# A change to a kernel

A Trainium2 kernel in raw Bass. Each change is traced through the code before it is run; then its result is given, and at the end why.

## The inputs

From the reference program:

~~~python
kernel_name = 'mk_adj_resnorm_d2_adj_r2_87d675'
~~~

The reference program's inputs, by name, type and shape:

~~~text
x: float32 [8, 1024, 128]
adj: int32 [1024, 1024]
L0_gnn_Wq: float32 [128, 128]
L0_gnn_bq: float32 [128]
L0_gnn_Wk: float32 [128, 128]
L0_gnn_bk: float32 [128]
L0_gnn_Wv: float32 [128, 128]
L0_gnn_bv: float32 [128]
L0_gnn_Wo: float32 [128, 128]
L0_gnn_bo: float32 [128]
L0_gnn_gamma: float32 [128]
L0_gnn_beta: float32 [128]
L1_gnn_W: float32 [128, 128]
L1_gnn_a: float32 [256, 1]
~~~

## The kernel

This version passes the check below. Parts that the changes do not touch are left out, as marked.

~~~python
import math
from contextlib import ExitStack
import numpy as np
import concourse.bass as bass
from concourse import mybir
F32 = mybir.dt.float32
F32R = mybir.dt.float32r
BF16 = mybir.dt.bfloat16
U8 = mybir.dt.uint8
I32 = mybir.dt.int32
ALU = mybir.AluOpType
ACT = mybir.ActivationFunctionType
AX = mybir.AxisListType
P = 128
HEADS = 4
SCORE_CLIP = 10.0
NEG_SLOPE = 0.2
LN_EPS = 1e-5
NEG_BIG = -1e30
def build(nc, x, adj, Wq, bq, Wk, bk, Wv, bv, Wo, bo, gamma, beta, W1, a1, out):
    B, N, F = x.shape
    assert F == P and N % P == 0
    NT = N // P
    DH = F // HEADS
    HALF = 512
    NH = N // HALF
    Q = 4
    NQ = N // Q
    assert NT * Q == DH and NT == 8
    SCALE = 1.0 / math.sqrt(DH)
    LO = float(np.exp(np.float32(-SCORE_CLIP)))
    HI = float(np.exp(np.float32(SCORE_CLIP)))
# ... lines 33 to 39 stand in the diff
        def sem(name):
            return ctx.enter_context(nc.semaphore(name))
        ident = sb("ident", [P, P])
# ... lines 43 to 49 stand in the diff
        bias_col = sb("bias_col", [P, 2])
        rows = sb("rows", [P, 4, F])
        a_sb = sb("a_sb", [P, 2])
        wa = sb("wa", [P, 2])
        eps_col = sb("eps_col", [P, 1])
        clip_t = sb("clip_t", [P, NT, N])
        keep_t = sb("keep_t", [P, NT, N], U8)
        bias_n = sb("bias_n", [P, NT, N], BF16)
        x_sb = sb("x_sb", [P, NT, F])
        xT = sb("xT", [P, N])
        k_st = sb("k_st", [P, HEADS, N], F32R)
        q_st = sb("q_st", [P, HEADS, N], F32R)
        v_sb = sb("v_sb", [P, NT, F])
# ... lines 63 to 71 stand in the diff
        mean = sb("mean", [P, NT])
        f_var = sb("f_var", [P, NT])
        ln_var = sb("ln_var", [P, NT])
        rstd_col = sb("rstd_col", [P, NT])
        sd_col = sb("sd_col", [P, NT, 2])
        row_max = sb("row_max", [P, NT])
        m_col = sb("m_col", [P, NT])
        u_cols = sb("u_cols", [P, 2, NT])
        d_slope = sb("d_slope", [P, NT])
        m_tmp = sb("m_tmp", [P, NT])
        den = sb("den", [P, NT])
        q_hi = u_sb[:, 0, :].bitcast(F32R)
        q_lo = u_sb[:, 1, :].bitcast(F32R)
        k_hi = u_sb[:, 2, :].bitcast(F32R)
        k_lo = u_sb[:, 3, :].bitcast(F32R)
# ... lines 87 to 113 stand in the diff
        wT_ps = sem("wT_ps")
        wT_ready = sem("wT_ready")
        wa_ps = sem("wa_ps")
# ... lines 117 to 124 left out
        lo_ready = sem("lo_ready")
        v_ready = sem("v_ready")
        stacked = sem("stacked")
        scores_ready = sem("scores_ready")
        exp_ready = sem("exp_ready")
        probs_ready = sem("probs_ready")
        u_ready = sem("u_ready")
        u_saved = sem("u_saved")
        sums_done = sem("sums_done")
# ... lines 134 to 139 stand in the diff
        var_ready = sem("var_ready")
        rstd_ready = sem("rstd_ready")
        act_chain = sem("act_chain")
        dve_chain = sem("dve_chain")
        x1_ready = sem("x1_ready")
        x1T_ps = sem("x1T_ps")
        x1T_ready = sem("x1T_ready")
# ... lines 147 to 149 left out
        sd_ready = sem("sd_ready")
        wh_ready = sem("wh_ready")
        m_ready = sem("m_ready")
        mrow_ps = sem("mrow_ps")
        slope_ready = sem("slope_ready")
        shifted = sem("shifted")
        exp1_ready = sem("exp1_ready")
        probs1_ready = sem("probs1_ready")
        h_ps = sem("h_ps")
# ... lines 159 to 169 stand in the diff
            sp.dma_start(u_sb[:].bitcast(I32), adj.rearrange("(t p) c -> p t c", p=P)
                         ).then_inc(adj_loaded, 16)
            for n, w in enumerate((Wq, Wk, Wv, Wo, W1)):
                sp.dma_start(w_nat[:, n, :], w).then_inc(w_loaded, 16)
            for n, b in enumerate((bq, bk)):
# ... lines 175 to 192 left out
            def batch(i, last):
                if not last:
                    sp.wait_ge(xb_ready, i * 2 + 2)
                    sp.dma_start(x_sb[:], x[bass.ds(i + 1, 1)].rearrange("a (t p) f -> p (a t) f", p=P)
                                 ).then_inc(x_loaded, 16)
                    stack(i + 1)
                sp.wait_ge(out_ready, i + 1)
                sp.dma_start(out[bass.ds(i, 1)].rearrange("a (t p) f -> p (a t) f", p=P),
                             out_sb.rearrange("p (t f) -> p t f", f=F)).then_inc(out_stored, 16)
            stack(0)
            with sp.Fori(0, B - 1) as i:
                batch(i, False)
            batch(B - 1, True)
            sp.wait_ge(out_stored, 16 * B + 16)
        @block.gpsimd
# ... lines 208 to 214 stand in the diff
            pool.memset(eps_col[:], LN_EPS).then_inc(consts, 1)
            pool.wait_ge(memsets, 5)
            pool.memset(one_hot[:, DH - 1:DH], 1.0).then_inc(consts, 1)
# ... lines 218 to 224 stand in the diff
            for h in range(HEADS):
                pool.wait_ge(consts, 6 + h)
                pool.memset(quad_first[h * DH:h * DH + 1, :], 1.0).then_inc(consts, 1)
# ... lines 228 to 234 stand in the diff
                                       ).then_inc(xb_ready, 1)
            with pool.Fori(0, B) as i:
                batch(i)
# ... lines 238 to 252 stand in the diff
                act.activation(xT[:], ps[0][:], ACT.Copy).then_inc(xT_ready, 1)
            def high_parts(i):
                act.wait_ge(q_ps, i + 1)
# ... lines 256 to 289 stand in the diff
                def exp1(t):
                    act.wait_ge(shifted, i * NT + t + 1)
                    act.activation(e_sb[:, t % E_SLOTS, :], e_sb[:, t % E_SLOTS, :], ACT.Exp
                                   ).then_inc(exp1_ready, 1)
                for t in range(NT):
                    if t >= E_SLOTS:
                        act.wait_ge(probs1_ready, i * NT + t - E_SLOTS + 1)
                    act.activation(e_sb[:, t % E_SLOTS, :], ps[0][:], ACT.Identity,
                                   bias=d_slope[:, t:t + 1]).then_inc(slope_ready, 1)
# ... lines 299 to 315 stand in the diff
            pe.wait_ge(w_loaded, 12 * 16)
            for n in range(5):
                mm = pe.transpose(ps_u[:, n * F:(n + 1) * F], w_nat[:, n, :], ident[:])
            mm.then_inc(wT_ps, 1)
            for t in range(NT):
# ... lines 321 to 323 left out
                for m in range(2):
                    dst = ps[m][:].bitcast(BF16)
# ... lines 326 to 334 left out
            def queries_keys(i):
# ... lines 336 to 338 left out
                mm.then_inc(xT_ps, 1)
                pe.wait_ge(xT_ready, i + 1)
                for n, (dst, done) in enumerate(((ps[1], q_ps), (ps[0], k_ps))):
                    for half in range(NH):
                        s = slice(half * HALF, (half + 1) * HALF)
                        mm = pe.matmul(dst[:, s], w_t[:, n, :], xT[:, s], start=True, stop=True)
                    mm.then_inc(done, 1)
            def values(i):
                for t in range(NT):
# ... lines 348 to 381 stand in the diff
                            mm = pe.matmul(ps_sum[h * DH:(h + 1) * DH, 0:NQ],
                                           one_hot[:, DH - 1 - k:2 * DH - 1 - k],
# ... lines 384 to 431 stand in the diff
                    mm = pe.matmul(ps[1][:, t * P:(t + 1) * P], x1T[:, t * P:(t + 1) * P], w_nat[:, 4, :],
                                   start=True, stop=True)
# ... lines 434 to 478 stand in the diff
            dve.wait_ge(adj_loaded, 16)
            for t in range(NT):
                a_t = u_sb[:, t, :].bitcast(I32)
# ... lines 482 to 491 left out
                for m, dst, a, b, op1 in ((0, clip_t, HI, LO, ALU.max), (1, keep_t, 255.0, 0.0, ALU.add)):
                    dve.tensor_scalar(dst[:, :, q],
                                      ps[m][:].bitcast(BF16)[:, 0:N].rearrange("p (c q) -> p c q", q=P),
                                      a, b, ALU.mult, op1).then_inc(adj_used, 1)
            dve.wait_ge(wa_ps, 1)
            dve.tensor_copy(wa[:], ps_small[:, 0:2]).then_inc(wa_ready, 1)
            def low_parts(i):
                for n, (src, hi, lo) in enumerate(((ps[1], q_hi, q_lo), (ps[0], k_hi, k_lo))):
                    dve.wait_ge(hi_ready, i * 2 + n + 1)
                    dve.scalar_tensor_tensor(out=lo, in0=src[:], scalar=bias_col[:, n:n + 1],
                                             in1=hi.bitcast(F32), op0=ALU.add, op1=ALU.subtract
                                             ).then_inc(lo_ready, 1)
            def values(i):
# ... lines 505 to 598 stand in the diff
                def mask1(t):
                    dve.wait_ge(exp1_ready, i * NT + t + 1)
                    dve.tensor_tensor(p_sb[:, t, :], e_sb[:, t % E_SLOTS, :], keep_t[:, t, :], ALU.min
                                      ).then_inc(probs1_ready, 1)
                for t in range(NT):
                    dve.wait_ge(slope_ready, i * NT + t + 1)
                    dve.scalar_tensor_tensor(out=e_sb[:, t % E_SLOTS, :], in0=ps[1][:],
                                             scalar=sd_col[:, t, 1:2], in1=e_sb[:, t % E_SLOTS, :],
                                             op0=ALU.add, op1=ALU.max).then_inc(shifted, 1)
# ... lines 608 to 635 stand in the diff
    import numpy as _np
    import concourse.bacc as _bacc
# ... lines 638 to 641 left out
    for name in _INS:
        a = _np.ascontiguousarray(inputs[name])
        arrays[f"in_{name}"] = a
        args.append(nc.dram_tensor(f"in_{name}", a.shape, _mybir.dt.from_np(a.dtype),
                                   kind="ExternalInput").ap())
    shape = tuple(inputs["x"].shape)
    args.append(nc.dram_tensor("out_dram", shape, _mybir.dt.from_np(_np.dtype("float32")),
# ... lines 649 to 652 left out
~~~

## The check

Each version is built for the chip and then run in the instruction-level simulator with its race detector on. The run must end, and the outputs must be finite and agree with the reference within bounds. A version can fail by a data race, a semaphore race, a deadlock, NaN or inf, wrong values, a read of memory that it has not written, or a refusal by the build. The simulator fills memory that was never written with NaN and refuses most reads of bytes that still belong to an earlier tile. The race detector takes semaphore waits and drains, with what follows from them, as order. Queue order serves between TensorE's matmuls and transposes, except in the row-tile case below; on another engine it does not order a compute instruction's write after an earlier compute instruction's read, whatever the distance. It also counts as data races, when nothing orders them, two engines on one PSUM bank and 32-partition quadrant, reads included; two matmuls from different row tiles of one tiling mode into one bank and quadrant; and two Pool instructions in which different Q7 cores both read or both write the same 16 partitions, the cores being counted from each operand's start partition. A wait on an engine's compute instruction covers its earlier compute instructions. Most reads of SBUF or PSUM bytes last written under another tensor's name are refused, padding included.

## Change 1, to the kernel above

~~~diff
--- before.py
+++ after.py
@@ -33,7 +33,11 @@
     E_SLOTS = 3
     LAG = 2
     P_SLOTS = 2 * HEADS
+    SEL_ROWS = NT * Q * P // N
+    EARLY = 4
     STACKS = 8 * HEADS
+    GROUPS = ((0, 1), (2, 3), (4, 5), (6, 7))
+    last_of = {g[-1]: n for n, g in enumerate(GROUPS)}
     with ExitStack() as ctx:
         def sb(name, shape, dt=F32):
             return ctx.enter_context(nc.sbuf_tensor(name, shape, dt))
@@ -43,7 +47,7 @@
         ident_bf = sb("ident_bf", [P, P], BF16)
         ones32 = sb("ones32", [P, DH])
         one_hot = sb("one_hot", [P, 2 * DH - 1])
-        sel = sb("sel", [P, NT * Q, P], BF16)
+        sel = sb("sel", [P, NT * Q, P], F32R)
         quad_first = sb("quad_first", [P, 1])
         w_nat = sb("w_nat", [P, 5, F])
         w_t = sb("w_t", [P, 5, F])
@@ -63,9 +67,7 @@
         e_sb = sb("e_sb", [P, E_SLOTS, N])
         p_sb = sb("p_sb", [P, P_SLOTS, N])
         u_sb = sb("u_sb", [P, NT, N])
-        r_sb = sb("r_sb", [P, NQ])
-        r_rest = sb("r_rest", [P, 2, NQ])
-        r_part = sb("r_part", [P, 3, NQ], BF16)
+        r_part = sb("r_part", [P, 2, NQ], F32R)
         x1 = sb("x1", [P, NT, F])
         stats = sb("stats", [P, NT, 6])
         halves = sb("halves", [P, 4, NT])
@@ -87,27 +89,29 @@
         adj_bf = [p_sb[:, n, 0:N // 2].bitcast(BF16) for n in range(2)]
         x1T = u_sb[:, 4, :]
         wh = u_sb[:, 5, :]
-        ctxT = p_sb[:, 0, :]
+        r_sb = e_sb[:, 0, 0:NQ]
+        parts = [p_sb[:, n, :] for n in (0, 6, 7, 0)]
         y0 = p_sb[:, 1, :]
         xb = p_sb[:, 2, :]
         z0 = p_sb[:, 3, :]
         x_beta = p_sb[:, 4, :]
         g0 = p_sb[:, 5, :]
-        hT = e_sb[:, 0, :]
-        den_sb = e_sb[:, 1, :]
-        h1 = p_sb[:, 0, :]
-        h_neg = p_sb[:, 1, :]
-        h_exp = p_sb[:, 2, :]
-        z1 = p_sb[:, 3, :]
-        out_sb = u_sb[:, 5, :]
+        hT = u_sb[:, 4, :]
+        h_exp = u_sb[:, 5, :]
+        h1 = u_sb[:, 6, :]
+        den_sb = u_sb[:, 7, :]
+        z1 = u_sb[:, 7, :]
+        out_sb = u_sb[:, 7, :]
         ps = [ctx.enter_context(nc.psum_tensor(f"ps{n}", [P, N], F32)) for n in range(2)]
         ps_u = ctx.enter_context(nc.psum_tensor("ps_u", [P, N], F32))
-        ps_sum = ctx.enter_context(nc.psum_tensor("ps_sum", [P, HALF], F32))
-        ps_small = ctx.enter_context(nc.psum_tensor("ps_small", [P, HALF], F32))
+        ps_rest = ctx.enter_context(nc.psum_tensor("ps_rest", [P, N], F32))
+        ps_sum = ps_rest[:, 0:HALF]
+        ps_small = ps_rest[:, HALF:N]
         w_loaded = sem("w_loaded")
         adj_loaded = sem("adj_loaded")
         memsets = sem("memsets")
         consts = sem("consts")
+        sel_ready = sem("sel_ready")
         adj_cmp = sem("adj_cmp")
         adj_ps = sem("adj_ps")
         adj_used = sem("adj_used")
@@ -134,6 +138,7 @@
         r_split = sem("r_split")
         r_ps = sem("r_ps")
         u_scaled = sem("u_scaled")
+        projected = sem("projected")
         added = sem("added")
         o_ps = sem("o_ps")
         xb_ready = sem("xb_ready")
@@ -159,11 +164,20 @@
         hT_ready = sem("hT_ready")
         den_ready = sem("den_ready")
         hp_ps = sem("hp_ps")
-        neg_ready = sem("neg_ready")
+        den_inv = sem("den_inv")
+        h1_ready = sem("h1_ready")
         elu_exp = sem("elu_exp")
         out_ready = sem("out_ready")
         out_stored = sem("out_stored")
+        ADDS = sum(len(g) - 1 for g in GROUPS) + 1
         DVE_CHAIN = 24
+        ACT_CHAIN = 4
+        def adds_before(j):
+            return sum(1 for g in GROUPS for c in g[1:] if c < j)
+        TAIL_PE = {5: "turn"}
+        TAIL_ACT = {3: "save", 5: "divide", 7: "elu", 17: "rstd"}
+        TAIL_DVE = {3: "den", 4: "inverse", 7: "residual", 9: "elu", 11: "stats0", 13: "stats1",
+                    15: "variance", 19: "out0", 21: "out1"}
         block = ctx.enter_context(nc.Block())
         @block.sync
         def _(sp):
@@ -208,7 +222,7 @@
         def _(pool):
             pool.memset(ident[:], 0.0).then_inc(memsets, 1)
             pool.memset(ident_bf[:], 0.0).then_inc(memsets, 1)
-            pool.memset(sel[:], 0.0).then_inc(memsets, 1)
+            pool.memset(p_sb[:, 2:2 + SEL_ROWS, :], 0.0).then_inc(memsets, 1)
             pool.memset(quad_first[:], 0.0).then_inc(memsets, 1)
             pool.memset(one_hot[:], 0.0).then_inc(memsets, 1)
             pool.memset(ones32[:], 1.0).then_inc(consts, 1)
@@ -218,7 +232,7 @@
             for m in (ident, ident_bf):
                 pool.affine_select(out=m[:], in_=m[:], compare_op=ALU.not_equal, fill=1.0, base=0,
                                    pattern=[[-1, P]], channel_multiplier=1).then_inc(consts, 1)
-            sel_v = sel[:].rearrange("p k (h d) -> p k h d", h=HEADS)
+            sel_v = p_sb[:, 2:2 + SEL_ROWS, :].rearrange("p a (k h d) -> p (a k) h d", h=HEADS, d=DH)
             pool.affine_select(out=sel_v, in_=sel_v, compare_op=ALU.not_equal, fill=1.0, base=0,
                                pattern=[[-1, NT * Q], [-DH, HEADS], [0, DH]], channel_multiplier=1
                                ).then_inc(consts, 1)
@@ -228,7 +242,7 @@
             pool.wait_ge(w_loaded, 12 * 16)
             def batch(i):
                 pool.wait_ge(x_loaded, i * 16 + 16)
-                pool.wait_ge(sums_done, i * NT + NT)
+                pool.wait_ge(u_ready, (i + 1) * NT * NH)
                 for dst, row in ((xb, 1), (x_beta, 3)):
                     pool.tensor_tensor(dst.rearrange("p (t f) -> p t f", f=F), x_sb[:],
                                        rows[:, row:row + 1, :].broadcast_to([P, NT, F]), ALU.add
@@ -238,15 +252,19 @@
         @block.scalar
         def _(act):
             act.preload_act_table_set("natural_log_exp_and_others")
+            act.wait_ge(consts, 10)
+            act.activation(sel[:].rearrange("p k m -> p (k m)"),
+                           p_sb[:, 2:2 + SEL_ROWS, :].rearrange("p a c -> p (a c)"), ACT.Copy
+                           ).then_inc(sel_ready, 1)
             act.wait_ge(wT_ps, 1)
             act.activation(w_t[:, 0:4, :].rearrange("p a f -> p (a f)"), ps_u[:, 0:4 * F], ACT.Copy
                            ).then_inc(wT_ready, 1)
             act.activation(w_t[:, 4, :], ps_u[:, 4 * F:5 * F], ACT.Copy).then_inc(wT_ready, 1)
-            def rstd_of(i, k):
+            def rstd_of(i, k, step):
                 act.wait_ge(var_ready, i * 3 + k + 1)
                 act.activation(ln_var[:], f_var[:], ACT.Ln, bias=eps_col[:], scale=1.0 / F
                                ).then_inc(act_chain, 1)
-                act.wait_ge(act_chain, i * 3 + k + 1)
+                act.wait_ge(act_chain, i * ACT_CHAIN + step)
                 act.activation(rstd_col[:], ln_var[:], ACT.Exp, scale=-0.5).then_inc(rstd_ready, 1)
             def save_xT(i):
                 act.wait_ge(xT_ps, i + 1)
@@ -256,34 +274,47 @@
                 act.activation(q_hi, ps[1][:], ACT.Identity, bias=bias_col[:, 0:1]).then_inc(hi_ready, 1)
                 act.wait_ge(k_ps, i + 1)
                 act.activation(k_hi, ps[0][:], ACT.Identity, bias=bias_col[:, 1:2]).then_inc(hi_ready, 1)
-            def batch(i, last):
+            def first_layer(i, tail):
                 def save_u(j, half):
                     act.wait_ge(u_ready, i * NT * NH + j * NH + half + 1)
-                    if j == 0 and half == 0:
-                        act.wait_ge(stacked, i * STACKS * 16 + STACKS * 16)
-                        act.wait_ge(out_stored, i * 16 + 16)
+                    if half == 0:
+                        if j == 0:
+                            act.wait_ge(stacked, i * STACKS * 16 + STACKS * 16)
+                        elif j == 5 and tail:
+                            act.wait_ge(out_ready, i)
+                        elif j == NT - 1:
+                            act.wait_ge(out_stored, i * 16 + 16)
                     act.activation(u_sb[:, j, half * HALF:(half + 1) * HALF],
                                    ps_u[:, half * HALF:(half + 1) * HALF], ACT.Copy).then_inc(u_saved, 1)
+                for g in range(NT * HEADS):
+                    act.wait_ge(scores_ready, i * NT * HEADS + g + 1)
+                    if g >= E_SLOTS:
+                        act.wait_ge(probs_ready, i * NT * HEADS + g - E_SLOTS + 1)
+                    elif tail:
+                        act.wait_ge(probs1_ready, i * NT - (NT - 1 - g) % E_SLOTS)
+                    act.activation(e_sb[:, g % E_SLOTS, :], ps[g % 2][:], ACT.Exp, scale=SCALE
+                                   ).then_inc(exp_ready, 1)
+                    if tail and g in TAIL_ACT:
+                        second_end(i - 1, TAIL_ACT[g])
+                    j, half = divmod(g - 2 * HEADS - LAG + 1, HEADS)
+                    if j >= 0 and half < NH:
+                        save_u(j, half)
+                saved = max(0, NT * HEADS - 2 * HEADS - LAG + 1)
                 for j in range(NT):
-                    for h in range(HEADS):
-                        g = j * HEADS + h
-                        act.wait_ge(scores_ready, i * NT * HEADS + g + 1)
-                        if g >= E_SLOTS:
-                            act.wait_ge(probs_ready, i * NT * HEADS + g - E_SLOTS + 1)
-                        act.activation(e_sb[:, g % E_SLOTS, :], ps[g % 2][:], ACT.Exp, scale=SCALE
-                                       ).then_inc(exp_ready, 1)
-                        if j and h >= 2:
-                            save_u(j - 1, h - 2)
-                save_u(NT - 1, 0)
-                save_u(NT - 1, 1)
+                    for half in range(NH):
+                        if j * HEADS + half >= saved:
+                            save_u(j, half)
+            def layers(i, last):
                 if not last:
                     save_xT(i + 1)
-                rstd_of(i, 0)
+                rstd_of(i, 0, 1)
                 if not last:
                     high_parts(i + 1)
-                rstd_of(i, 1)
-                act.wait_ge(x1T_ps, i + 1)
-                act.activation(x1T, ps_u[:], ACT.Copy).then_inc(x1T_ready, 1)
+                rstd_of(i, 1, 2)
+                for half in range(NH):
+                    s = slice(half * HALF, (half + 1) * HALF)
+                    act.wait_ge(x1T_ps, i * 2 + half + 1)
+                    act.activation(x1T[:, s], ps_u[:, s], ACT.Copy).then_inc(x1T_ready, 1)
                 act.wait_ge(wh_ps, i + 1)
                 act.activation(wh, ps[1][:], ACT.Copy).then_inc(wh_ready, 1)
                 act.wait_ge(mrow_ps, i * 2 + 1)
@@ -299,17 +330,33 @@
                     if t:
                         exp1(t - 1)
                 exp1(NT - 1)
-                act.wait_ge(h_ps, i + 1)
-                act.wait_ge(probs1_ready, i * NT + NT)
-                act.activation(hT, ps_u[:], ACT.Copy).then_inc(hT_ready, 1)
-                act.wait_ge(neg_ready, i + 1)
-                act.activation(h_exp, h_neg, ACT.Exp).then_inc(elu_exp, 1)
-                rstd_of(i, 2)
+            def second_end(i, step):
+                if step == "save":
+                    act.wait_ge(h_ps, i * 2 + 2)
+                    act.activation(hT, ps_u[:], ACT.Copy).then_inc(hT_ready, 1)
+                elif step == "divide":
+                    act.wait_ge(hp_ps, i + 1)
+                    act.wait_ge(den_inv, i + 1)
+                    for t in range(NT):
+                        ins = act.activation(h1[:, t * P:(t + 1) * P], ps_u[:, t * P:(t + 1) * P],
+                                             ACT.Identity, scale=den[:, t:t + 1])
+                    ins.then_inc(h1_ready, 1)
+                elif step == "elu":
+                    act.wait_ge(h1_ready, i + 1)
+                    act.activation(h_exp, h1, ACT.Relu, scale=-1.0).then_inc(act_chain, 1)
+                    act.wait_ge(act_chain, i * ACT_CHAIN + 3)
+                    act.activation(h_exp, h_exp, ACT.Exp, scale=-1.0).then_inc(elu_exp, 1)
+                elif step == "rstd":
+                    rstd_of(i, 2, 4)
             save_xT(0)
             high_parts(0)
+            first_layer(0, False)
             with act.Fori(0, B - 1) as i:
-                batch(i, False)
-            batch(B - 1, True)
+                layers(i, False)
+                first_layer(i + 1, True)
+            layers(B - 1, True)
+            for step in TAIL_ACT.values():
+                second_end(B - 1, step)
         @block.tensor
         def _(pe):
             pe.wait_ge(consts, 10)
@@ -348,34 +395,42 @@
                     mm = pe.matmul(ps_u[:, t * P:(t + 1) * P], xT[:, t * P:(t + 1) * P], w_t[:, 2, :],
                                    start=True, stop=True)
                 mm.then_inc(v_ps, 1)
-            def batch(i, last):
-                def scores(j, h):
-                    g = j * HEADS + h
-                    if g < 2:
+            def scores(i, j, h, tail):
+                g = j * HEADS + h
+                if g == 0:
+                    if tail:
+                        pe.wait_ge(slope_ready, i * NT)
+                    else:
                         pe.wait_ge(lo_ready, i * 2 + 2)
-                        pe.wait_ge(stacked, i * STACKS * 16 + STACKS * 16)
-                    else:
-                        pe.wait_ge(exp_ready, i * NT * HEADS + g - 1)
-                    for half in range(NH):
-                        s = slice(half * HALF, (half + 1) * HALF)
-                        mm = pe.matmul(ps[g % 2][:, s], k_st[:, h, j * P:(j + 1) * P], q_st[:, h, s],
-                                       start=True, stop=True)
-                    mm.then_inc(scores_ready, 1)
+                    pe.wait_ge(stacked, i * STACKS * 16 + STACKS * 16)
+                elif g == 1:
+                    if tail:
+                        pe.wait_ge(shifted, i * NT)
+                else:
+                    pe.wait_ge(exp_ready, i * NT * HEADS + g - 1)
+                for half in range(NH):
+                    s = slice(half * HALF, (half + 1) * HALF)
+                    mm = pe.matmul(ps[g % 2][:, s], k_st[:, h, j * P:(j + 1) * P], q_st[:, h, s],
+                                   start=True, stop=True)
+                mm.then_inc(scores_ready, 1)
+            def first_layer(i, tail):
                 def probs(j, h):
                     return p_sb[:, (j * HEADS + h) % P_SLOTS, :]
                 def times_v(j, half):
-                    if half == 0:
-                        pe.wait_ge(probs_ready, i * NT * HEADS + (j + 1) * HEADS)
                     if j:
                         pe.wait_ge(u_saved, i * NT * NH + (j - 1) * NH + half + 1)
-                    else:
+                    elif half == 0:
                         pe.wait_ge(v_ready, i + 1)
+                        if tail:
+                            pe.wait_ge(h1_ready, i)
                     s = slice(half * HALF, (half + 1) * HALF)
                     for h in range(HEADS):
                         d = slice(h * DH, (h + 1) * DH)
                         mm = pe.matmul(ps_u[d, s], v_sb[:, j, d], probs(j, h)[:, s], start=True, stop=True)
                     mm.then_inc(u_ready, 1)
                 def sums(j, quarters):
+                    if quarters[0] == 0:
+                        pe.wait_ge(probs_ready, i * NT * HEADS + (j + 1) * HEADS)
                     for c in quarters:
                         k = j * Q + c
                         for h in range(HEADS):
@@ -384,48 +439,67 @@
                                            probs(j, h)[:, c * NQ:(c + 1) * NQ],
                                            start=(k == 0), stop=(k == NT * Q - 1),
                                            skip_group_check=True)
-                    if c == Q - 1:
+                    if k == NT * Q - 1:
                         mm.then_inc(sums_done, 1)
-                for g in range(NT * HEADS + HEADS + LAG):
+                for g in range(EARLY if tail else 0, NT * HEADS + HEADS + LAG):
                     if g < NT * HEADS:
-                        scores(g // HEADS, g % HEADS)
+                        scores(i, g // HEADS, g % HEADS, tail)
+                    if tail and g in TAIL_PE:
+                        second_end(i - 1)
                     j, piece = divmod(g - HEADS - LAG, HEADS)
                     if j >= 0 and piece < 2:
-                        times_v(j, piece)
+                        sums(j, (2 * piece, 2 * piece + 1))
                     elif j >= 0:
-                        sums(j, (2 * piece - 4, 2 * piece - 3))
+                        times_v(j, piece - 2)
+            def layers(i, last):
+                def project(n, half):
+                    j = GROUPS[n][-1]
+                    final = n == len(GROUPS) - 1
+                    if half == 0 and n == 0:
+                        pe.wait_ge(u_saved, (i + 1) * NT * NH)
+                    if half == 0 or final:
+                        pe.wait_ge(added, i * ADDS + adds_before(j + 1) + (half if final else 0))
+                    for t in range(half * NT // 2, (half + 1) * NT // 2):
+                        mm = pe.matmul(ps_u[:, t * P:(t + 1) * P], parts[n][:, t * P:(t + 1) * P],
+                                       w_t[:, 3, :], start=(n == 0), stop=final, skip_group_check=True)
+                    if n == 0 and half == 1:
+                        mm.then_inc(projected, 1)
+                    if final:
+                        mm.then_inc(o_ps, 1)
                 pe.wait_ge(r_split, i + 1)
+                pe.wait_ge(sel_ready, 1)
                 pe.wait_ge(exp_ready, (i + 1) * NT * HEADS)
+                todo = []
                 for j in range(NT):
                     if j >= 2:
                         pe.wait_ge(u_scaled, i * NT + j - 1)
                     for c in range(Q):
-                        for n in range(3):
+                        for n in range(2):
                             mm = pe.matmul(ps[j % 2][:, c * NQ:(c + 1) * NQ], sel[:, j * Q + c, :],
-                                           r_part[:, n, :], start=(n == 0), stop=(n == 2))
+                                           r_part[:, n, :], start=(n == 0), stop=(n == 1))
                     mm.then_inc(r_ps, 1)
-                pe.wait_ge(added, (i + 1) * (NT - 1))
-                pe.wait_ge(u_saved, (i + 1) * NT * NH)
-                for t in range(NT):
-                    mm = pe.matmul(ps_u[:, t * P:(t + 1) * P], ctxT[:, t * P:(t + 1) * P], w_t[:, 3, :],
-                                   start=True, stop=True)
-                mm.then_inc(o_ps, 1)
+                    for n, half in ((n, half) for n in range(len(GROUPS) - 1) for half in range(2)):
+                        if j == min(GROUPS[n][-1] + 2 + half, NT - 1):
+                            project(n, half)
+                project(len(GROUPS) - 1, 0)
+                project(len(GROUPS) - 1, 1)
                 if not last:
                     queries_keys(i + 1)
-                pe.wait_ge(x1_ready, i + 1)
-                for t in range(NT):
-                    mm = pe.transpose(ps_u[:, t * P:(t + 1) * P], x1[:, t, :], ident[:])
-                mm.then_inc(x1T_ps, 1)
-                pe.wait_ge(x1T_ready, i + 1)
-                if not last:
-                    pe.wait_ge(lo_ready, i * 2 + 4)
                 for half in range(NH):
+                    pe.wait_ge(x1_ready, i * 2 + half + 1)
+                    for t in range(half * NT // 2, (half + 1) * NT // 2):
+                        mm = pe.transpose(ps_u[:, t * P:(t + 1) * P], x1[:, t, :], ident[:])
+                    mm.then_inc(x1T_ps, 1)
+                for half in range(NH):
+                    pe.wait_ge(x1T_ready, i * 2 + half + 1)
                     s = slice(half * HALF, (half + 1) * HALF)
-                    mm = pe.matmul(ps[0][:, s], wa[:, 1:2].broadcast_to([P, P]), x1T[:, s],
+                    mm = pe.matmul(ps_rest[:, s], wa[:, 1:2].broadcast_to([P, P]), x1T[:, s],
                                    start=True, stop=True)
                 mm.then_inc(drow_ps, 1)
-                for t in range(NT):
-                    mm = pe.matmul(ps_small[:, 2 * t:2 * t + 2], x1T[:, t * P:(t + 1) * P], wa[:],
+                if not last:
+                    pe.wait_ge(lo_ready, i * 2 + 4)
+                for t in range(NT):
+                    mm = pe.matmul(ps[0][:, 2 * t:2 * t + 2], x1T[:, t * P:(t + 1) * P], wa[:],
                                    start=True, stop=True)
                 mm.then_inc(sd_ps, 1)
                 for t in range(NT):
@@ -434,45 +508,57 @@
                 mm.then_inc(wh_ps, 1)
                 if not last:
                     values(i + 1)
-                pe.wait_ge(m_ready, i + 1)
                 pe.wait_ge(wh_ready, i + 1)
-                for n, dst in ((1, ps[0]), (0, ps[1])):
-                    for t in range(NT):
-                        mm = pe.matmul(dst[:, t * P:(t + 1) * P],
-                                       u_cols[:, n, t:t + 1].broadcast_to([P, P]),
-                                       ident[:], start=True, stop=True)
-                    mm.then_inc(mrow_ps, 1)
+                for half in range(NH):
+                    pe.wait_ge(m_ready, i * 2 + half + 1)
+                    for n, dst in ((1, ps[0]), (0, ps[1])):
+                        for t in range(half * NT // 2, (half + 1) * NT // 2):
+                            mm = pe.transpose(dst[:, t * P:(t + 1) * P],
+                                              u_cols[:, n, t:t + 1].broadcast_to([P, P]), ident[:])
+                        if half:
+                            mm.then_inc(mrow_ps, 1)
                 if not last:
                     pe.wait_ge(v_ready, i + 2)
-                for t in range(NT):
+                def sums1(group):
+                    for half in range(NH):
+                        s = slice(half * HALF, (half + 1) * HALF)
+                        for c in range(4):
+                            mm = pe.matmul((ps_sum, ps_small)[half][c * DH:(c + 1) * DH, :], ones32[:],
+                                           p_sb[:, 4 * group + c, s], start=(group == 0),
+                                           stop=(group == 1), skip_group_check=True)
+                    mm.then_inc(h_ps, 1)
+                for t in range(NT):
+                    if t == NT - 1 and not last:
+                        for g in range(2):
+                            scores(i + 1, 0, g, True)
                     pe.wait_ge(probs1_ready, i * NT + t + 1)
                     for half in range(NH):
                         s = slice(half * HALF, (half + 1) * HALF)
                         pe.matmul(ps_u[:, s], wh[:, t * P:(t + 1) * P], p_sb[:, t, s],
                                   start=(t == 0), stop=(t == NT - 1), skip_group_check=True)
-                    if t % 4 == 3:
-                        for half in range(NH):
-                            s = slice(half * HALF, (half + 1) * HALF)
-                            for c in range(4):
-                                mm = pe.matmul((ps_sum, ps_small)[half][c * DH:(c + 1) * DH, :], ones32[:],
-                                               p_sb[:, t - 3 + c, s], start=(t == 3),
-                                               stop=(t == NT - 1), skip_group_check=True)
-                mm.then_inc(h_ps, 1)
+                    if t == 3:
+                        sums1(0)
+                if not last:
+                    for g in range(2, EARLY):
+                        scores(i + 1, 0, g, True)
+                sums1(1)
+            def second_end(i):
+                pe.wait_ge(den_ready, i * 2 + 2)
+                for t in range(NT):
+                    pe.matmul(ps_small[:, t:t + 1], den_sb[:, t * P:(t + 1) * P], quad_first[:],
+                              start=True, stop=True)
                 pe.wait_ge(hT_ready, i + 1)
-                pe.wait_ge(den_ready, i * 2 + 2)
-                for t in range(NT):
-                    pe.matmul(ps[0][:, t:t + 1], den_sb[:, t * P:(t + 1) * P], quad_first[:],
-                              start=True, stop=True)
-                for t in range(NT):
-                    mm = pe.transpose(ps[1][:, t * P:(t + 1) * P], hT[:, t * P:(t + 1) * P], ident[:])
+                for t in range(NT):
+                    mm = pe.transpose(ps_u[:, t * P:(t + 1) * P], hT[:, t * P:(t + 1) * P], ident[:])
                 mm.then_inc(hp_ps, 1)
-                pe.wait_ge(neg_ready, i + 1)
             queries_keys(0)
             values(0)
-            pe.wait_ge(v_ready, 1)
+            first_layer(0, False)
             with pe.Fori(0, B - 1) as i:
-                batch(i, False)
-            batch(B - 1, True)
+                layers(i, False)
+                first_layer(i + 1, True)
+            layers(B - 1, True)
+            second_end(B - 1)
         @block.vector
         def _(dve):
             dve.wait_ge(consts, 10)
@@ -505,94 +591,138 @@
                 dve.wait_ge(v_ps, i + 1)
                 dve.tensor_tensor(v_sb[:], ps_u[:].rearrange("p (t f) -> p t f", f=F),
                                   rows[:, 0:1, :].broadcast_to([P, NT, F]), ALU.add).then_inc(v_ready, 1)
-            def batch(i, last):
+            def tiles(ap):
+                return ap.rearrange("p (t f) -> p t f", f=F)
+            HALF_TILES = (range(0, NT // 2), range(NT // 2, NT))
+            def first_layer(i, end):
+                for g in range(NT * HEADS):
+                    j = g // HEADS
+                    if g % HEADS == 0:
+                        if j >= 2:
+                            dve.wait_ge(u_ready, i * NT * NH + (j - 1) * NH)
+                        elif end:
+                            dve.wait_ge(h_ps, i * 2 - 1 + j)
+                    dve.wait_ge(exp_ready, i * NT * HEADS + g + 1)
+                    dve.scalar_tensor_tensor(out=p_sb[:, g % P_SLOTS, :], in0=e_sb[:, g % E_SLOTS, :],
+                                             scalar=LO, in1=clip_t[:, j, :], op0=ALU.max,
+                                             op1=ALU.min).then_inc(probs_ready, 1)
+                    if end and g in TAIL_DVE:
+                        end(TAIL_DVE[g])
+            def layers(i, last):
                 steps = [0]
-                def chain(ins):
+                def mark(ins):
                     steps[0] += 1
                     ins.then_inc(dve_chain, 1)
-                    dve.wait_ge(dve_chain, i * DVE_CHAIN + steps[0])
-                def tiles(ap):
-                    return ap.rearrange("p (t f) -> p t f", f=F)
-                def rstd(src, k):
-                    for t in range(NT):
+                    return steps[0]
+                def need(step):
+                    dve.wait_ge(dve_chain, i * DVE_CHAIN + step)
+                def chain(ins):
+                    need(mark(ins))
+                def take_stats(src, which):
+                    for t in which:
                         ins = dve.bn_stats(stats[:, t, :], src[:, t, :])
-                    chain(ins)
+                    return ins
+                def variance():
+                    step = mark(dve.tensor_tensor(halves[:, 1, :], stats[:, :, 1], stats[:, :, 4],
+                                                  ALU.subtract))
                     dve.tensor_tensor(halves[:, 0, :], stats[:, :, 1], stats[:, :, 4], ALU.add)
                     dve.tensor_tensor(halves[:, 2, :], stats[:, :, 2], stats[:, :, 5], ALU.add)
-                    chain(dve.tensor_tensor(halves[:, 1, :], stats[:, :, 1], stats[:, :, 4], ALU.subtract))
+                    need(step)
+                    step = mark(dve.tensor_tensor(halves[:, 3, :], halves[:, 1, :], halves[:, 1, :],
+                                                  ALU.mult))
                     dve.tensor_scalar(mean[:], halves[:, 0, :], 0.5, None, ALU.mult)
-                    chain(dve.tensor_tensor(halves[:, 3, :], halves[:, 1, :], halves[:, 1, :], ALU.mult))
+                    need(step)
                     dve.scalar_tensor_tensor(out=f_var[:], in0=halves[:, 3, :], scalar=F / 4,
                                              in1=halves[:, 2, :], op0=ALU.mult, op1=ALU.add
                                              ).then_inc(var_ready, 1)
-                def normalise(src, dst, k):
-                    dve.wait_ge(rstd_ready, i * 3 + k + 1)
-                    for t in range(NT):
+                def normalise(src, dst, which):
+                    for t in which:
                         ins = dve.tensor_scalar(dst[:, t, :], src[:, t, :], mean[:, t:t + 1],
                                                 rstd_col[:, t:t + 1], ALU.subtract, ALU.mult)
                     return ins
+                dve.wait_ge(sums_done, i + 1)
+                chain(dve.reciprocal(r_sb, ps_sum[:, 0:NQ]))
+                chain(dve.tensor_copy(r_part[:, 0, :], r_sb))
+                dve.tensor_tensor(r_part[:, 1, :], r_sb, r_part[:, 0, :].bitcast(F32), ALU.subtract
+                                  ).then_inc(r_split, 1)
+                dve.wait_ge(u_saved, (i + 1) * NT * NH)
+                starts = {g[0]: n for n, g in enumerate(GROUPS)}
+                group_of = {j: n for n, g in enumerate(GROUPS) for j in g}
+                def add(j):
+                    n = group_of[j]
+                    dve.wait_ge(u_scaled, i * NT + j + 1)
+                    if j - 1 not in starts:
+                        dve.wait_ge(added, i * ADDS + adds_before(j))
+                    for s in (slice(0, N),) if j < NT - 1 else (slice(0, HALF), slice(HALF, N)):
+                        dve.tensor_tensor(parts[n][:, s], parts[n][:, s], u_sb[:, j, s], ALU.add
+                                          ).then_inc(added, 1)
                 for j in range(NT):
-                    if j >= 2:
-                        dve.wait_ge(sums_done, i * NT + j - 1)
-                    for h in range(HEADS):
-                        g = j * HEADS + h
-                        dve.wait_ge(exp_ready, i * NT * HEADS + g + 1)
-                        dve.scalar_tensor_tensor(out=p_sb[:, g % P_SLOTS, :], in0=e_sb[:, g % E_SLOTS, :],
-                                                 scalar=LO, in1=clip_t[:, j, :], op0=ALU.max,
-                                                 op1=ALU.min).then_inc(probs_ready, 1)
-                dve.wait_ge(sums_done, i * NT + NT)
-                chain(dve.reciprocal(r_sb[:], ps_sum[:, 0:NQ]))
-                chain(dve.tensor_copy(r_part[:, 0, :], r_sb[:]))
-                chain(dve.tensor_tensor(r_rest[:, 0, :], r_sb[:], r_part[:, 0, :], ALU.subtract))
-                chain(dve.tensor_copy(r_part[:, 1, :], r_rest[:, 0, :]))
-                chain(dve.tensor_tensor(r_rest[:, 1, :], r_rest[:, 0, :], r_part[:, 1, :], ALU.subtract))
-                dve.tensor_copy(r_part[:, 2, :], r_rest[:, 1, :]).then_inc(r_split, 1)
-                dve.wait_ge(u_saved, (i + 1) * NT * NH)
-                for j in range(NT + 1):
-                    if j < NT:
-                        dve.wait_ge(r_ps, i * NT + j + 1)
-                        dst = ctxT if j == 0 else u_sb[:, j, :]
-                        dve.tensor_tensor(dst, u_sb[:, j, :], ps[j % 2][:], ALU.mult).then_inc(u_scaled, 1)
-                    if j >= 2:
-                        dve.wait_ge(u_scaled, i * NT + j)
-                        if j > 2:
-                            dve.wait_ge(added, i * (NT - 1) + j - 2)
-                        dve.tensor_tensor(ctxT, ctxT, u_sb[:, j - 1, :], ALU.add).then_inc(added, 1)
-                dve.wait_ge(o_ps, i + 1)
+                    if j in starts and starts[j] == len(GROUPS) - 1:
+                        dve.wait_ge(projected, i + 1)
+                    dve.wait_ge(r_ps, i * NT + j + 1)
+                    dst = parts[starts[j]] if j in starts else u_sb[:, j, :]
+                    dve.tensor_tensor(dst, u_sb[:, j, :], ps[j % 2][:], ALU.mult).then_inc(u_scaled, 1)
+                    if j and j - 1 not in starts:
+                        add(j - 1)
+                add(NT - 1)
                 dve.wait_ge(xb_ready, i * 2 + 2)
-                chain(dve.tensor_tensor(y0, ps_u[:], xb, ALU.add))
-                rstd(tiles(y0), 0)
+                for half in range(NH):
+                    s = slice(half * HALF, (half + 1) * HALF)
+                    dve.wait_ge(o_ps, i * 2 + half + 1)
+                    step = mark(dve.tensor_tensor(y0[:, s], ps_u[:, s], xb[:, s], ALU.add))
+                    if half:
+                        take_stats(tiles(y0), HALF_TILES[0])
+                    else:
+                        first = step
+                        need(first)
+                need(step)
+                chain(take_stats(tiles(y0), HALF_TILES[1]))
+                variance()
                 for t in range(NT):
                     ins = dve.scalar_tensor_tensor(out=tiles(g0)[:, t, :], in0=tiles(y0)[:, t, :],
                                                    scalar=mean[:, t:t + 1], in1=rows[:, 2, :],
                                                    op0=ALU.subtract, op1=ALU.mult)
                 chain(ins)
                 dve.wait_ge(rstd_ready, i * 3 + 1)
-                for t in range(NT):
-                    ins = dve.scalar_tensor_tensor(out=tiles(z0)[:, t, :], in0=tiles(g0)[:, t, :],
-                                                   scalar=rstd_col[:, t:t + 1], in1=tiles(x_beta)[:, t, :],
-                                                   op0=ALU.mult, op1=ALU.add)
-                chain(ins)
-                rstd(tiles(z0), 1)
-                normalise(tiles(z0), x1, 1).then_inc(x1_ready, 1)
+                done = []
+                for which in HALF_TILES:
+                    for t in which:
+                        ins = dve.scalar_tensor_tensor(out=tiles(z0)[:, t, :], in0=tiles(g0)[:, t, :],
+                                                       scalar=rstd_col[:, t:t + 1],
+                                                       in1=tiles(x_beta)[:, t, :],
+                                                       op0=ALU.mult, op1=ALU.add)
+                    done.append(mark(ins))
+                need(done[0])
+                take_stats(tiles(z0), HALF_TILES[0])
+                need(done[1])
+                chain(take_stats(tiles(z0), HALF_TILES[1]))
+                variance()
+                dve.wait_ge(rstd_ready, i * 3 + 2)
+                for which in HALF_TILES:
+                    normalise(tiles(z0), x1, which).then_inc(x1_ready, 1)
                 if not last:
                     low_parts(i + 1)
                 dve.wait_ge(drow_ps, i + 1)
                 dve.wait_ge(sd_ps, i + 1)
-                dve.tensor_copy(sd_col[:].rearrange("p t c -> p (t c)"), ps_small[:, 0:2 * NT]
+                dve.tensor_copy(sd_col[:].rearrange("p t c -> p (t c)"), ps[0][:, 0:2 * NT]
                                 ).then_inc(sd_ready, 1)
-                for t in range(NT):
-                    ins = dve.tensor_tensor_reduce(p_sb[:, t, :], ps[0][:], bias_n[:, t, :], 1.0, NEG_BIG,
-                                                   ALU.add, ALU.max, row_max[:, t:t + 1])
-                chain(ins)
-                dve.wait_ge(sd_ready, i + 1)
-                chain(dve.tensor_tensor(m_tmp[:], row_max[:], sd_col[:, :, 0], ALU.add))
-                dve.tensor_scalar(d_slope[:], sd_col[:, :, 1], NEG_SLOPE, None, ALU.mult)
-                chain(dve.scalar_tensor_tensor(out=m_col[:], in0=m_tmp[:], scalar=NEG_SLOPE, in1=m_tmp[:],
-                                               op0=ALU.mult, op1=ALU.max))
-                dve.tensor_tensor(u_cols[:, 0, :], sd_col[:, :, 0], m_col[:], ALU.subtract)
-                dve.scalar_tensor_tensor(out=u_cols[:, 1, :], in0=sd_col[:, :, 0], scalar=NEG_SLOPE,
-                                         in1=m_col[:], op0=ALU.mult, op1=ALU.subtract).then_inc(m_ready, 1)
+                for half, which in enumerate(HALF_TILES):
+                    w = slice(which[0], which[-1] + 1)
+                    for t in which:
+                        ins = dve.tensor_tensor_reduce(p_sb[:, t, :], ps_rest[:], bias_n[:, t, :], 1.0,
+                                                       NEG_BIG, ALU.add, ALU.max, row_max[:, t:t + 1])
+                    chain(ins)
+                    if half == 0:
+                        dve.wait_ge(sd_ready, i + 1)
+                    step = mark(dve.tensor_tensor(m_tmp[:, w], row_max[:, w], sd_col[:, w, 0], ALU.add))
+                    dve.tensor_scalar(d_slope[:, w], sd_col[:, w, 1], NEG_SLOPE, None, ALU.mult)
+                    need(step)
+                    chain(dve.scalar_tensor_tensor(out=m_col[:, w], in0=m_tmp[:, w], scalar=NEG_SLOPE,
+                                                   in1=m_tmp[:, w], op0=ALU.mult, op1=ALU.max))
+                    dve.tensor_tensor(u_cols[:, 0, w], sd_col[:, w, 0], m_col[:, w], ALU.subtract)
+                    dve.scalar_tensor_tensor(out=u_cols[:, 1, w], in0=sd_col[:, w, 0], scalar=NEG_SLOPE,
+                                             in1=m_col[:, w], op0=ALU.mult, op1=ALU.subtract
+                                             ).then_inc(m_ready, 1)
                 if not last:
                     values(i + 1)
                 dve.wait_ge(mrow_ps, i * 2 + 2)
@@ -608,28 +738,48 @@
                     if t:
                         mask1(t - 1)
                 mask1(NT - 1)
-                dve.wait_ge(h_ps, i + 1)
-                dve.tensor_copy(den_sb[:, 0:HALF], ps_sum[:]).then_inc(den_ready, 1)
-                dve.tensor_copy(den_sb[:, HALF:N], ps_small[:]).then_inc(den_ready, 1)
-                dve.wait_ge(hp_ps, i + 1)
-                chain(dve.reciprocal(den[:], ps[0][:, 0:NT]))
-                chain(dve.tensor_tensor(tiles(h1), tiles(ps[1][:]),
-                                        den[:].unsqueeze(2).broadcast_to([P, NT, F]), ALU.mult))
-                dve.tensor_scalar(h_neg, h1, 0.0, None, ALU.min).then_inc(neg_ready, 1)
-                chain(dve.scalar_tensor_tensor(out=tiles(z1), in0=tiles(h1), scalar=0.0, in1=x1[:],
-                                               op0=ALU.max, op1=ALU.add))
-                dve.wait_ge(elu_exp, i + 1)
-                chain(dve.scalar_tensor_tensor(out=h1, in0=h_exp, scalar=-1.0, in1=z1,
-                                               op0=ALU.add, op1=ALU.add))
-                rstd(tiles(h1), 2)
-                normalise(tiles(h1), tiles(out_sb), 2).then_inc(out_ready, 1)
-                dve.wait_ge(out_ready, i + 1)
-                assert steps[0] == DVE_CHAIN, steps
+                left = {}
+                def end(step):
+                    if step == "den":
+                        dve.wait_ge(h_ps, i * 2 + 2)
+                        dve.tensor_copy(den_sb[:, 0:HALF], ps_sum).then_inc(den_ready, 1)
+                        dve.tensor_copy(den_sb[:, HALF:N], ps_small).then_inc(den_ready, 1)
+                    elif step == "inverse":
+                        dve.wait_ge(hp_ps, i + 1)
+                        dve.reciprocal(den[:], ps_small[:, 0:NT]).then_inc(den_inv, 1)
+                    elif step == "residual":
+                        dve.wait_ge(h1_ready, i + 1)
+                        left["z1"] = mark(dve.scalar_tensor_tensor(
+                            out=tiles(z1), in0=tiles(h1), scalar=0.0, in1=x1[:], op0=ALU.max,
+                            op1=ALU.add))
+                    elif step == "elu":
+                        need(left["z1"])
+                        dve.wait_ge(elu_exp, i + 1)
+                        left["h1"] = mark(dve.scalar_tensor_tensor(
+                            out=h1, in0=h_exp, scalar=-1.0, in1=z1, op0=ALU.add, op1=ALU.add))
+                    elif step == "stats0":
+                        need(left["h1"])
+                        take_stats(tiles(h1), HALF_TILES[0])
+                    elif step == "stats1":
+                        left["stats"] = mark(take_stats(tiles(h1), HALF_TILES[1]))
+                    elif step == "variance":
+                        need(left["stats"])
+                        variance()
+                    elif step == "out0":
+                        dve.wait_ge(rstd_ready, i * 3 + 3)
+                        normalise(tiles(h1), tiles(out_sb), HALF_TILES[0])
+                    elif step == "out1":
+                        normalise(tiles(h1), tiles(out_sb), HALF_TILES[1]).then_inc(out_ready, 1)
+                        assert steps[0] == DVE_CHAIN, steps
+                return end
             low_parts(0)
             values(0)
+            first_layer(0, None)
             with dve.Fori(0, B - 1) as i:
-                batch(i, False)
-            batch(B - 1, True)
+                first_layer(i + 1, layers(i, False))
+            end = layers(B - 1, True)
+            for step in TAIL_DVE.values():
+                end(step)
 _INS = ["x", "adj", "L0_gnn_Wq", "L0_gnn_bq", "L0_gnn_Wk", "L0_gnn_bk", "L0_gnn_Wv", "L0_gnn_bv",
         "L0_gnn_Wo", "L0_gnn_bo", "L0_gnn_gamma", "L0_gnn_beta", "L1_gnn_W", "L1_gnn_a"]
 def kernel(**inputs):
~~~

### Trace

1. Diff, in order.
- Constants: `SEL_ROWS` = 8\*4\*128/1024 = 4, `EARLY` = 4, `GROUPS` of two j's each.
- `sel` and `r_part` become F32R; `r_sb` moves to `e_sb` slot 0; `parts` are `p_sb` rows 0, 6, 7, 0.
- `hT`, `h_exp`, `h1`, `den_sb`, `z1`, `out_sb` move to `u_sb` rows 4 to 7.
- `ps_rest` of two banks replaces two one-bank tensors.
- New semaphores: `sel_ready`, `projected`, `den_inv`, `h1_ready`.
- Pool builds `sel` in `p_sb[:, 2:6]`; ACT copies it; xb waits on `u_ready`.
- ACT, PE and DVE are split into `first_layer`, `layers` and a delayed `second_end`/`end`.
- PE's output projection becomes four accumulating passes over `ps_u`.

2. PSUM room: `ps0`, `ps1`, `ps_u` and `ps_rest` are 4 KiB per partition each, two banks each. That is eight banks, exactly full.

3. Do the chain counts agree with `DVE_CHAIN = 24`? Marks: r 2, y0 2, stats 1, variance 2, g0 1, z0 2, stats 1, variance 2, two halves of m at 3 each = 6, z1 1, h1 1, stats 1, variance 2. The sum is 24. ACT: rstd steps 1, 2, 4 and elu step 3, which matches `ACT_CHAIN = 4`. Both agree.

4. `sel` staging: the five memsets precede `pool.wait_ge(memsets, 5)`, and the select runs before consts 10. ACT waits on consts 10 and writes `sel`; PE waits `sel_ready`. DVE first writes `p_sb` row 2 at g = 2, after `exp_ready`, which covers ACT's earlier copy. The writer of row 2 is ordered.

5. `r_sb` over `e_sb` slot 0: slot 0's last exp reader is DVE at g = 30. The reciprocal waits `sums_done`, and the last `sums` waits `probs_ready` 32, so that read has finished. ACT's next write to slot 0 is after `mrow_ps`, which follows `m_ready`. Closed.

6. Tail, first trips (new batch 1). `scores` g = 0 waits `slope_ready` 8, g = 1 waits `shifted` 8, so both `ps` tensors are free. ACT exp g = 0, 1, 2 waits `probs1_ready` 7, 8, 6, which are the last users t = 6, 7, 5 of slots 0, 1, 2. PE g = 2, 3 need only exps 0 and 1, then `sums1(1)` gives `h_ps` 2. DVE probs j = 0 waits `h_ps` 1, j = 1 waits 2. No cycle.

7. Tail, the turn. After g = 3 ACT saves `hT` and DVE copies `den_sb`. PE at g = 5 needs exps 0..3, then `den_ready` 2 and `hT_ready` 1, and gives `hp_ps`. DVE after g = 4 waits `hp_ps`; ACT after g = 5 waits `den_inv`. PE's `sums(0)` into `ps_sum` comes at g = 6, after the den copy. `times_v(0,0)` at g = 8 waits `h1_ready`. ACT's rstd at 17 waits the DVE variance done at 15, and DVE `out0` at 19 waits that rstd. All move forward.

8. `u_sb` reuse: `save_u` j = 5 waits `out_ready`, which covers reads of `h_exp` and `h1`; j = 7 waits `out_stored`. Row 4 is rewritten after `u_ready`, issued behind PE's transposes of `hT`. `z1` over `den_sb` follows `hp_ps`; `out_sb` over `z1` follows `need(left["h1"])`. Are save indices complete? The loop covers 0..22 of `j*4+half`; the rest from 23 are j = 6, 7. Complete.

9. Slot reuse in `p_sb`: at j = 2 DVE waits `u_ready` 2, both halves of `times_v(0)`. `sums(0)` now precedes these on PE, so both readers are done. Pool's xb wait on `u_ready` 16 covers the last sums likewise.

10. Projection counters: `ADDS` = 5. Group 0 waits added 1, group 1 waits 2, group 2 waits 3, the last half 0 waits 4 and half 1 waits 5. `project(0, half)` runs at j = 3 and 4, so DVE's wait on `projected` at j = 6 is met. Row 0 is rewritten only then. Ordering closes.

11. Projection arithmetic. The line is `mm = pe.matmul(ps_u[:, t * P:(t + 1) * P], parts[n]..., start=(n == 0), stop=final, skip_group_check=True)`, with t inside n. Does the start flag reach further than its own 128 columns? Each output is 128 fp32 columns = 512 bytes, so t = 0..3 share bank 0 of `ps_u` and t = 4..7 share bank 1, on all four quadrants. The Trainium skill's PSUM page states that a matmul with the first flag clears written bits over the whole 2 KiB bank in the quadrants it writes, not just its own columns, and that a later flagless matmul overwrites where a bit is clear.

12. By hand, half 0, n = 0. t = 0 starts: bits set on columns 0..127. t = 1 starts: the bank's bits are cleared, then 128..255 set. t = 2 does the same with 256..383, t = 3 with 384..511. At the end only columns 384..511 have bits; the data of t = 0, 1, 2 is present but unmarked. n = 1 at t = 0, `start=False`: bit clear, so group 1 overwrites group 0's product. t = 1 and t = 2 likewise; t = 3 adds. n = 2 and n = 3 then add everywhere. Half 1 repeats this in bank 1: t = 4, 5, 6 lose group 0, t = 7 keeps it.

13. Could anything restore the bits between? TensorE instructions between the passes are the `sel` matmuls into `ps[0]` and `ps[1]`, other banks. The group check that might object is turned off by `skip_group_check=True`. The old code ran one start-and-stop matmul per t over the complete `ctxT`, so lost bits did not matter there. Nothing restores the sum.

14. Do other accumulations share the fault? `sums` keeps one group per 32-partition quadrant in `ps_sum`; `sums1` does too. The `wh` product has one group per bank, halves apart. The `sel` matmuls finish each column block's two passes before the next block's start. Only the projection is wrong.

15. Effect: six of eight row tiles in every batch lack the contributions of key tiles j = 0 and 1, about a quarter of the attention sum before `Wo`. `y0 = ps_u + xb` takes this through two normalisations and the second layer. The values stay finite, since overwritten partial sums are ordinary numbers. The kernel otherwise splits its operands to keep fp32 accuracy, which suggests tight bounds.

16. Weighing: waits, slots and counters traced above close, so no race or hang is expected first. The bank-wide clear is certain on every schedule and is silent. The forecast is that the run ends with finite outputs that disagree with the reference; the remaining doubt is whether the bounds would absorb the lost quarter.

Verdict before the run: it gives wrong values (chance of passing: 7 in 100).

### Result

The version failed with a data race.

~~~text
RaceCondition: Single-core race (core 0)
READ(halves) without proper synchronization with prior op WRITE(halves) which is DVE instruction #104, but this READ is only synchronized with DVE instructions through #103.
Prior Instruction I-2465 : DVE TensorTensor out=[dt.float32@halves_set:[[32, 128], [1, 8]]] in=[dt.float32@stats_set+1:[[48, 128], [6, 8]], dt.float32@stats_set+4:[[48, 128], [6, 8]]] op=AluOpType.add 
Current Instruction I-2471 : DVE TensorScalarPtr out=[dt.float32@mean_set:[[8, 128], [1, 8]]] in=[dt.float32@halves_set:[[32, 128], [1, 8]], 0.5] op0=AluOpType.mult reverse0=False op1=AluOpType.bypass reverse1=False apply_transpose=False is_tensor_scalar_addr=False is_scalar_tensor_tensor=False is_tensor_tensor_scan=False negate_second_output=False 
~~~

## Trying a fix

The message says that the DVE `tensor_scalar` into `mean` reads `halves`, written by add #104, while its order reaches only #103. In `variance()`, change 1 marks the `halves[:, 1, :]` subtract first, then issues both adds unmarked; `need(step)` therefore covers the subtract and not the add into `halves[:, 0, :]`. The same slip follows: `mean` is issued after the marked multiply, so the next `need(step)` misses it, yet the `g0` loop reads `mean` without another wait. Each mark must come last of its group. Swapping the order inside `variance()` mends all three calls and keeps both marks; extra marks would break `DVE_CHAIN`. Separately, steps 11 and 12 show the projection's start flag clearing its neighbours' bits, so only the first tile of each bank may start.

~~~diff
--- before.py
+++ after.py
@@ -462,5 +462,6 @@
                     for t in range(half * NT // 2, (half + 1) * NT // 2):
                         mm = pe.matmul(ps_u[:, t * P:(t + 1) * P], parts[n][:, t * P:(t + 1) * P],
-                                       w_t[:, 3, :], start=(n == 0), stop=final, skip_group_check=True)
+                                       w_t[:, 3, :], start=(n == 0 and t % (NT // 2) == 0),
+                                       stop=final, skip_group_check=True)
                     if n == 0 and half == 1:
                         mm.then_inc(projected, 1)
@@ -624,12 +625,12 @@
                     return ins
                 def variance():
+                    dve.tensor_tensor(halves[:, 0, :], stats[:, :, 1], stats[:, :, 4], ALU.add)
+                    dve.tensor_tensor(halves[:, 2, :], stats[:, :, 2], stats[:, :, 5], ALU.add)
                     step = mark(dve.tensor_tensor(halves[:, 1, :], stats[:, :, 1], stats[:, :, 4],
                                                   ALU.subtract))
-                    dve.tensor_tensor(halves[:, 0, :], stats[:, :, 1], stats[:, :, 4], ALU.add)
-                    dve.tensor_tensor(halves[:, 2, :], stats[:, :, 2], stats[:, :, 5], ALU.add)
                     need(step)
+                    dve.tensor_scalar(mean[:], halves[:, 0, :], 0.5, None, ALU.mult)
                     step = mark(dve.tensor_tensor(halves[:, 3, :], halves[:, 1, :], halves[:, 1, :],
                                                   ALU.mult))
-                    dve.tensor_scalar(mean[:], halves[:, 0, :], 0.5, None, ALU.mult)
                     need(step)
                     dve.scalar_tensor_tensor(out=f_var[:], in0=halves[:, 3, :], scalar=F / 4,
~~~

Each wait now follows the last write of its group, so `mean`, the multiply and the later `g0` reads are covered; `DVE_CHAIN` stays 24 because `variance()` still marks twice. In the projection, t = 0 and t = 4 clear their banks, the other tiles overwrite on clear bits, and later groups add. The main risks are a later race that the first stop hid and the numerical bounds of the two-part reciprocal. Chance of passing: 70 in 100.

The patched version passed the check.

The run confirms that the reordered marks and the new start flag pass together; it ran neither hunk alone, nor on a chip. The reorder cures the race. It gives up issuing the adds and `mean` between a mark and its wait. "Each mark must come last of its group" is too strong: the row 2 add could follow the marked subtract, because the marked multiply comes later and its wait precedes `f_var`.

## Why change 1 failed

The deciding rule comes from the check: a wait on an engine's compute instruction covers that instruction and its earlier compute instructions, and Vector queue order alone does not order a read after a write.

The earlier kernel issued rows 0 and 2 first and put `chain` on the row 1 subtract; it likewise issued `mean` before the chained multiply. Each wait thus covered what was read next.

On a chip, the Trainium skill's Vector engine page says issue order alone does not protect a same-engine read, but that one intervening Vector instruction removed the measured staleness. Two stand between this pair, so by that measurement only the checker objects; this kernel was not run on a chip.

The trace in hindsight. Step 3 counted the marks in `variance()` as 2 and closed on the total of 24. That count is right, but it says nothing of order: the step never asked which instruction carried `mark` or what `need(step)` then covered. No other step looked inside `variance()` (step 7 only placed it in the tail), so step 16's expectation that no race comes first was unsupported for this block and false, and so was its forecast that the run ends with finite outputs.

Steps 11 to 13 named a second fault, `start=(n == 0)` clearing a whole bank for each t. That reasoning agrees with the PSUM page, but its wrong values were never seen in a run: the race stopped the failing version first, and the patched version changed the flag as well.

To carry over. When a change puts a semaphore mark ahead of instructions that it used to follow, list what each later wait still covers and check every following access that depends on those instructions against that list; an unchanged mark total proves nothing about order.
